# Projection phase: the normalised rows and the high transposed columns kept by ScalarE copies instead of DMAs, with semaphores and SP waits reworked

A Trainium2 kernel in raw Bass, reviewed for correctness before it was run.

## The reference

~~~python
import numpy as np
import jax
import jax.numpy as jnp
def _softmax(x, axis=-1):
    return jax.nn.softmax(x, axis=axis)
def _gelu(x):
    return jax.nn.gelu(x, approximate=True)
def _silu(x):
    return jax.nn.silu(x)
def _sigmoid(x):
    return jax.nn.sigmoid(x)
def _layernorm(x, axis=-1, eps=1e-05):
    m = jnp.mean(x, axis=axis, keepdims=True)
    v = jnp.var(x, axis=axis, keepdims=True)
    return (x - m) / jnp.sqrt(v + eps)
def _scatter_add(tgt, idx, src, axis=0):
    return tgt.at[idx].add(src)
def _segment_sum(src, seg, n):
    return jax.ops.segment_sum(src, seg, n)
kernel_name = 'mk_recurrent_d1_jaxref_r8_f1a464'
def setup_inputs(seed: int=0):
    np.random.seed(seed)
    _w = jnp.asarray
    def _L0_attn_setup():
        import jax, jax.numpy as jnp
        import numpy as np
        HIDDEN = 256
        HEADS = 16
        HEAD_DIM = HIDDEN // HEADS
        NEG = -10000000000.0
        key = jax.random.key(seed)
        k1, k2, k3 = jax.random.split(key, 3)
        x = jax.random.normal(k1, (2, 256, HIDDEN), dtype=jnp.float32)
        w_qkv = jax.random.normal(k2, (HIDDEN, 3 * HIDDEN), dtype=jnp.float32) / np.sqrt(HIDDEN)
        w_out = jax.random.normal(k3, (HIDDEN, HIDDEN), dtype=jnp.float32) / np.sqrt(HIDDEN)
        return {'x': x, 'w_qkv': w_qkv, 'w_out': w_out}
    _L0_attn_in = _L0_attn_setup()
    def _L0_ffn_setup():
        import jax, jax.numpy as jnp
        import numpy as np
        N_BLOCKS = 6
        DIM = 256
        HIDDEN = 4 * DIM
        LN_EPS = 1e-05
        W_SCALE = 0.02
        def _block(x, w1, b1, w2, b2):
            h = jax.nn.gelu(jnp.einsum('bsd,hd->bsh', x, w1) + b1, approximate=False)
            return jnp.einsum('bsh,dh->bsd', h, w2) + b2 + x
        def _layernorm(x, g, b):
            mu = jnp.mean(x, axis=-1, keepdims=True)
            var = jnp.mean(jnp.square(x - mu), axis=-1, keepdims=True)
            return (x - mu) * jax.lax.rsqrt(var + LN_EPS) * g + b
        key = jax.random.key(seed)
        ks = jax.random.split(key, 4)
        x = jax.random.normal(ks[0], (4, 256, DIM), dtype=jnp.float32)
        W1 = jax.random.normal(ks[1], (N_BLOCKS, HIDDEN, DIM), dtype=jnp.float32) * W_SCALE
        B1 = jnp.zeros((N_BLOCKS, HIDDEN), dtype=jnp.float32)
        W2 = jax.random.normal(ks[2], (N_BLOCKS, DIM, HIDDEN), dtype=jnp.float32) * W_SCALE
        B2 = jnp.zeros((N_BLOCKS, DIM), dtype=jnp.float32)
        LN_G = jnp.ones((N_BLOCKS - 1, DIM), dtype=jnp.float32)
        LN_B = jnp.zeros((N_BLOCKS - 1, DIM), dtype=jnp.float32)
        return {'x': x, 'W1': W1, 'B1': B1, 'W2': W2, 'B2': B2, 'LN_G': LN_G, 'LN_B': LN_B}
    _L0_ffn_in = _L0_ffn_setup()
    _d = {'L0_attn_x': _L0_attn_in['x'], 'L0_attn_w_qkv': _L0_attn_in['w_qkv'], 'L0_attn_w_out': _L0_attn_in['w_out'], 'L0_ffn_W1': _L0_ffn_in['W1'], 'L0_ffn_B1': _L0_ffn_in['B1'], 'L0_ffn_W2': _L0_ffn_in['W2'], 'L0_ffn_B2': _L0_ffn_in['B2'], 'L0_ffn_LN_G': _L0_ffn_in['LN_G'], 'L0_ffn_LN_B': _L0_ffn_in['LN_B']}
    _x0 = _d['L0_attn_x']
    _d['L0_attn_x'] = jax.random.normal(jax.random.fold_in(jax.random.key(seed), 1), (4, 1024, 256), dtype=_x0.dtype)
    del _x0
    return _d
def reference(L0_attn_x, L0_attn_w_qkv, L0_attn_w_out, L0_ffn_W1, L0_ffn_B1, L0_ffn_W2, L0_ffn_B2, L0_ffn_LN_G, L0_ffn_LN_B):
    def _L0_attn_ref(x, w_qkv, w_out):
        import jax, jax.numpy as jnp
        import numpy as np
        HIDDEN = 256
        HEADS = 16
        HEAD_DIM = HIDDEN // HEADS
        NEG = -10000000000.0
        b, s, _ = x.shape
        qkv = x @ w_qkv
        qkv = qkv.reshape(b, s, 3, HEADS, HEAD_DIM)
        q, k, v = (qkv[:, :, 0], qkv[:, :, 1], qkv[:, :, 2])
        scale = jnp.sqrt(jnp.float32(HEAD_DIM)).astype(x.dtype)
        q = q / scale
        scores = jnp.einsum('bqhd,bkhd->bhqk', q, k)
        causal_mask = jnp.arange(s)[:, None] >= jnp.arange(s)[None, :]
        scores = jnp.where(causal_mask[None, None], scores, NEG)
        attn = jax.nn.softmax(scores, axis=-1)
        out = jnp.einsum('bhqk,bkhd->bqhd', attn, v).reshape(b, s, HIDDEN)
        return out @ w_out
    def _L0_ffn_ref(x, W1, B1, W2, B2, LN_G, LN_B):
        import jax, jax.numpy as jnp
        import numpy as np
        N_BLOCKS = 6
        DIM = 256
        HIDDEN = 4 * DIM
        LN_EPS = 1e-05
        W_SCALE = 0.02
        def _block(x, w1, b1, w2, b2):
            h = jax.nn.gelu(jnp.einsum('bsd,hd->bsh', x, w1) + b1, approximate=False)
            return jnp.einsum('bsh,dh->bsd', h, w2) + b2 + x
        def _layernorm(x, g, b):
            mu = jnp.mean(x, axis=-1, keepdims=True)
            var = jnp.mean(jnp.square(x - mu), axis=-1, keepdims=True)
            return (x - mu) * jax.lax.rsqrt(var + LN_EPS) * g + b
        for i in range(N_BLOCKS):
            x = _block(x, W1[i], B1[i], W2[i], B2[i])
            if i < N_BLOCKS - 1:
                x = _layernorm(x, LN_G[i], LN_B[i])
        return x
    x = L0_attn_x
    xn = _layernorm(x, axis=-1)
    s = _L0_attn_ref(xn, L0_attn_w_qkv, L0_attn_w_out)
    g = _silu(_L0_ffn_ref(xn, L0_ffn_W1, L0_ffn_B1, L0_ffn_W2, L0_ffn_B2, L0_ffn_LN_G, L0_ffn_LN_B))
    x = x + s * g
    return x
_drawn_inputs = setup_inputs
def setup_inputs(seed=0):
    import zlib
    import numpy as np
    out = dict(_drawn_inputs(seed))
    spreads = {'L0_ffn_B1': (0.0, 0.8),
     'L0_ffn_B2': (0.0, 0.363),
     'L0_ffn_LN_G': (1.0, 0.568),
     'L0_ffn_LN_B': (0.0, 0.443)}
    factors = {}
    for name, (base, spread) in spreads.items():
        noise = np.random.default_rng([zlib.crc32(name.encode()), seed]).standard_normal(out[name].shape)
        drawn = base * np.exp(spread * noise) if base else spread * noise
        out[name] = jnp.asarray(drawn.astype(out[name].dtype))
    for name, factor in factors.items():
        out[name] = (out[name] * factor).astype(out[name].dtype)
    return out
~~~

## The kernel before

This version passed the check below.

Parts that the change does not touch are left out, as marked.

~~~python
from contextlib import ExitStack
import concourse.bass as bass
from concourse import mybir
F32 = mybir.dt.float32
F32R = mybir.dt.float32r
BF16 = mybir.dt.bfloat16
ALU = mybir.AluOpType
ACT = mybir.ActivationFunctionType
AX_X = mybir.AxisListType.X
P = 128
BATCH, SEQ, DIM = 4, 1024, 256
TOK = BATCH * SEQ
HEADS, HD = 16, 16
HALVES = DIM // P
GT = 512
TILES = GT // P
GROUPS = TOK // GT
PAIRS = GROUPS // 2
BLOCKS = 6
HID = 4 * DIM
CH = HID // P
EPS = 1e-5
HG = 4
QT = SEQ // P
BANK = 512
PARTS = 3
STACK = 6 * HD
ROWS = STACK + PARTS
EARLY = 10
TURN = 6
DVE_COLUMN, DVE_START = 2.5, 150
ACT_COLUMN, ACT_START = 2.0, 500
TO_OTHER, TO_TENSOR = 600, 380
OUT_DMAS = HG
NEG = -1.0e30
class Bufs:
    def __init__(self, nc, ctx):
        self.nc, self.ctx = nc, ctx
    def sb(self, name, shape, dt=F32):
        return self.ctx.enter_context(self.nc.sbuf_tensor(name, shape, dt))
    def ps(self, name, shape, dt=F32):
        return self.ctx.enter_context(self.nc.psum_tensor(name, shape, dt))
    def sem(self, name):
        return self.ctx.enter_context(self.nc.semaphore(name))
def wait_apart(eng, sem, value, passed):
    eng.wait_ge(sem, value)
    eng.sem_inc(passed, 1)
def project(nc, x, wqkv, scratch, keep):
    qd, kd, vd = scratch["q"], scratch["k"], scratch["v"]
    xth, xtl, xres, y, ident = keep["xth"], keep["xtl"], keep["xres"], keep["y"], keep["ident"]
    with ExitStack() as ctx:
        b = Bufs(nc, ctx)
        xin = [b.sb(f"p_xin{u}", [P, TILES, DIM]) for u in range(2)]
        w_raw = b.sb("p_w_raw", [P, HALVES, 3 * DIM])
        wh = b.sb("p_wh", [P, HALVES, 3 * DIM], F32R)
        wl = b.sb("p_wl", [P, HALVES, 3 * DIM], F32R)
        gth = [b.sb(f"p_gth{u}", [P, HALVES, GT], F32R) for u in range(2)]
        gtl = [b.sb(f"p_gtl{u}", [P, HALVES, GT], F32R) for u in range(2)]
        part = [b.sb(f"p_part{m}", [P, PARTS, GT], BF16) for m in range(4)]
        rest = [b.sb(f"p_rest{m}", [P, GT]) for m in range(4)]
        vout = [b.sb(f"p_vout{u}", [P, TILES, DIM]) for u in range(2)]
        stats = [b.sb(f"p_stats{u}", [P, TILES, 6]) for u in range(2)]
        mv = [b.sb(f"p_mv{u}", [P, TILES, 2]) for u in range(2)]
        var = [b.sb(f"p_var{u}", [P, TILES]) for u in range(2)]
        rstd = [b.sb(f"p_rstd{u}", [P, TILES]) for u in range(2)]
        tr_ps = b.ps("p_tr_ps", [P, HALVES, GT])
        qk_ps = [b.ps(f"p_qk_ps{m}", [P, GT]) for m in range(4)]
        v_ps = b.ps("p_v_ps", [P, TILES, DIM])
        w_loaded, w_high, w_split = b.sem("p_w_loaded"), b.sem("p_w_high"), b.sem("p_w_split")
        x_loaded = [b.sem(f"p_x_loaded{u}") for u in range(2)]
        stats_done, mean_done, var_ready = b.sem("p_stats_done"), b.sem("p_mean_done"), b.sem("p_var_ready")
        rstd_ready, normed = b.sem("p_rstd_ready"), b.sem("p_normed")
        xres_stored = [b.sem(f"p_xres_stored{u}") for u in range(2)]
        gt_stored = [b.sem(f"p_gt_stored{u}") for u in range(2)]
        transposed, high_done, low_done = b.sem("p_transposed"), b.sem("p_high_done"), b.sem("p_low_done")
        qk_done, part0_done, rest_done = b.sem("p_qk_done"), b.sem("p_part0_done"), b.sem("p_rest_done")
        part1_done, part2_done = b.sem("p_part1_done"), b.sem("p_part2_done")
        part_stored = [b.sem(f"p_part_stored{m}") for m in range(4)]
        v_done, v_copied = b.sem("p_v_done"), b.sem("p_v_copied")
        v_stored = [b.sem(f"p_v_stored{u}") for u in range(2)]
        ident_ready = b.sem("p_ident_ready")
        half_ready, passed = b.sem("p_half_ready"), b.sem("p_passed")
        block = ctx.enter_context(nc.Block())
        def pairs(eng, body):
            with eng.Fori(0, PAIRS - 1) as p:
                body(p, False)
            body(PAIRS - 1, True)
        @block.sync
        def _(sp):
            xg = x.rearrange("(g j p) d -> g p j d", p=P, j=TILES)
            def load_x(g, u):
                sp.dma_start(xin[u][:], xg[g]).then_inc(x_loaded[u], 16)
            load_x(0, 0)
            sp.dma_start(w_raw[:], wqkv.rearrange("(c p) n -> p c n", p=P)).then_inc(w_loaded, 16)
            load_x(1, 1)
            def keep_rows(g, u):
                sp.wait_ge(normed, g + 3)
                sp.dma_start(xres[:, bass.ds(TILES * g, TILES), :], y[u][:]).then_inc(xres_stored[u], 16)
            def keep_columns(g, u):
                sp.wait_ge(low_done, g + 2)
                sp.dma_start(xth[:, :, bass.ds(GT * g, GT)].bitcast(F32), gth[u][:].bitcast(F32)).then_inc(gt_stored[u], 16)
                sp.dma_start(xtl[:, :, bass.ds(GT * g, GT)].bitcast(F32), gtl[u][:].bitcast(F32)).then_inc(gt_stored[u], 16)
            def store(g, m):
                sp.wait_ge(part2_done, 4 * g + m + 5)
                rows = (qd if m < 2 else kd)[P * (m % 2):P * (m % 2) + P]
                sp.dma_start(rows[:, :, bass.ds(GT * g, GT)], part[m][:]).then_inc(part_stored[m], 16)
            keep_rows(0, 0)
            load_x(2, 0)
            keep_columns(0, 0)
            def body(p, left):
                for u in range(2):
                    g = 2 * p + u
                    more = left > 0 or u == 0
                    if more:
                        keep_rows(g + 1, 1 - u)
                    if left > u:
                        load_x(g + 3, 1 - u)
                    store(g, 0)
                    if more:
                        keep_columns(g + 1, 1 - u)
                    for m in range(1, 4):
                        store(g, m)
                    sp.wait_ge(v_copied, g + 2)
                    sp.dma_start(vd.rearrange("(g j p) d -> g p j d", p=P, j=TILES)[g], vout[u][:]).then_inc(v_stored[u], 16)
            with sp.Fori(0, PAIRS - 2) as p:
                body(p, 2)
            body(PAIRS - 2, 1)
            body(PAIRS - 1, 0)
            for u in range(2):
                sp.wait_ge(xres_stored[u], 16 * (PAIRS + 1))
                sp.wait_ge(gt_stored[u], 32 * (PAIRS + 1))
                sp.wait_ge(v_stored[u], 16 * (PAIRS + 1))
            for m in range(4):
                sp.wait_ge(part_stored[m], 16 * (GROUPS + 1))
        @block.gpsimd
        def _(pool):
            nc.gpsimd.memset(ident[:], 0.0).then_inc(ident_ready, 1)
            nc.gpsimd.memset(keep["mhalf"][:], -0.5).then_inc(half_ready, 1)
            pool.wait_ge(ident_ready, 1)
            nc.gpsimd.affine_select(out=ident[:], in_=ident[:], compare_op=ALU.not_equal, fill=1.0,
                                    base=0, pattern=[[-1, P]], channel_multiplier=1).then_inc(ident_ready, 1)
            pool.wait_ge(half_ready, 1)
            pool.sem_inc(part2_done, 4)
            def inverse(g, u):
                pool.wait_ge(var_ready, g + 1)
                nc.gpsimd.tensor_tensor(rstd[u][:], var[u][:], keep["mhalf"][:], ALU.pow).then_inc(rstd_ready, 1)
            def split_last(g, m):
                pool.wait_ge(part1_done, 4 * g + m + 1)
                nc.gpsimd.tensor_tensor(part[m][:, 2, :], rest[m][:], part[m][:, 1, :], ALU.subtract).then_inc(part2_done, 1)
            inverse(0, 0)
            inverse(1, 1)
            def body(p, last):
                for u in range(2):
                    g = 2 * p + u
                    for m in range(4):
                        split_last(g, m)
                        if m == 1 and not last:
                            inverse(g + 2, u)
            pairs(pool, body)
        @block.vector
        def _(dve):
            dve.sem_inc(normed, 2)
            dve.sem_inc(low_done, 1)
            dve.sem_inc(rest_done, 4)
            def statistics(g, u, n):
                dve.wait_ge(x_loaded[u], 16 * n)
                for j in range(TILES):
                    i = nc.vector.bn_stats(stats[u][:, j, :], xin[u][:, j, :])
                i.then_inc(stats_done, 1)
                wait_apart(dve, stats_done, g + 1, passed)
                for j in range(TILES):
                    i = nc.vector.bn_aggr(mv[u][:, j, :], stats[u][:, j, :])
                i.then_inc(mean_done, 1)
                dve.wait_ge(mean_done, g + 1)
                nc.vector.tensor_scalar(var[u][:], mv[u][:, :, 1], EPS, None, ALU.add).then_inc(var_ready, 1)
            def norm(g, u, n):
                dve.wait_ge(transposed, g + 1)
                dve.wait_ge(xres_stored[u], 16 * n)
                dve.wait_ge(rstd_ready, g + 1)
                for j in range(TILES):
                    i = nc.vector.tensor_scalar(y[u][:, j, :], xin[u][:, j, :], mv[u][:, j, 0:1],
                                                rstd[u][:, j:j + 1], ALU.subtract, ALU.mult)
                i.then_inc(normed, 1)
            def low(g, u):
                dve.wait_ge(high_done, g + 1)
                nc.vector.tensor_tensor(gtl[u][:], tr_ps[:], gth[u][:].bitcast(F32), ALU.subtract).then_inc(low_done, 1)
            def split_rest(g, m):
                dve.wait_ge(part0_done, 4 * g + m + 1)
                dve.wait_ge(part2_done, 4 * g + m + 1)
                nc.vector.scalar_tensor_tensor(rest[m][:], qk_ps[m][:], 0.25 if m < 2 else 1.0,
                                               part[m][:, 0, :], ALU.mult, ALU.subtract).then_inc(rest_done, 1)
            statistics(0, 0, 1)
            norm(0, 0, 1)
            dve.wait_ge(w_loaded, 16)
            nc.vector.tensor_copy(wh[:], w_raw[:]).then_inc(w_high, 1)
            low(0, 0)
            dve.wait_ge(w_high, 1)
            nc.vector.tensor_tensor(wl[:], w_raw[:], wh[:].bitcast(F32), ALU.subtract).then_inc(w_split, 1)
            statistics(1, 1, 1)
            def body(p, last):
                for u in range(2):
                    g = 2 * p + u
                    more = not (last and u == 1)
                    if more:
                        norm(g + 1, 1 - u, p + 1 + u)
                    split_rest(g, 0)
                    split_rest(g, 1)
                    if not last:
                        statistics(g + 2, u, p + 2)
                    if more:
                        low(g + 1, 1 - u)
                    split_rest(g, 2)
                    split_rest(g, 3)
            pairs(dve, body)
        @block.scalar
        def _(act):
            act.sem_inc(v_copied, 1)
            for u in range(2):
                act.sem_inc(xres_stored[u], 16)
                act.sem_inc(gt_stored[u], 32)
                act.sem_inc(v_stored[u], 16)
            for m in range(4):
                act.sem_inc(part_stored[m], 16)
            def high(g, u, n):
                act.wait_ge(transposed, g + 3)
                act.wait_ge(v_done, g + 1)
                act.wait_ge(gt_stored[u], 32 * n)
                nc.scalar.activation(gth[u][:], tr_ps[:], ACT.Copy).then_inc(high_done, 1)
            def part0(g, m):
                act.wait_ge(qk_done, 4 * g + m + 1)
                act.wait_ge(part_stored[m], 16 * g + 16)
                nc.scalar.activation(part[m][:, 0, :], qk_ps[m][:], ACT.Copy,
                                     scale=0.25 if m < 2 else 1.0).then_inc(part0_done, 1)
            def part1(g, m):
                act.wait_ge(rest_done, 4 * g + m + 5)
                nc.scalar.activation(part[m][:, 1, :], rest[m][:], ACT.Copy).then_inc(part1_done, 1)
            high(0, 0, 1)
            def body(p, last):
                for u in range(2):
                    g = 2 * p + u
                    part0(g, 0)
                    part0(g, 1)
                    part1(g, 0)
                    if not (last and u == 1):
                        high(g + 1, 1 - u, p + 1 + u)
                    part1(g, 1)
                    part0(g, 2)
                    part0(g, 3)
                    part1(g, 2)
                    part1(g, 3)
                    act.wait_ge(v_done, g + 3)
                    act.wait_ge(v_stored[u], 16 * p + 16)
                    nc.scalar.activation(vout[u][:], v_ps[:], ACT.Copy).then_inc(v_copied, 1)
            pairs(act, body)
        @block.tensor
        def _(pe):
            pe.sem_inc(transposed, 2)
            pe.sem_inc(v_done, 2)
            pe.wait_ge(ident_ready, 2)
            def transpose(g, u):
                pe.wait_ge(normed, g + 3)
                pe.wait_ge(low_done, g + 1)
                for c in range(HALVES):
                    for j in range(TILES):
                        i = nc.tensor.transpose(tr_ps[:, c, j * P:(j + 1) * P], y[u][:, j, c * P:(c + 1) * P], ident[:])
                i.then_inc(transposed, 1)
            transpose(0, 0)
            pe.wait_ge(w_split, 1)
            def body(p, last):
                for u in range(2):
                    g = 2 * p + u
                    pe.wait_ge(low_done, g + 2)
                    for m in range(4):
                        if m == 2 and not (last and u == 1):
                            transpose(g + 1, 1 - u)
                        pe.wait_ge(rest_done, 4 * g + m + 1)
                        cols = slice(P * m, P * m + P)
                        for c in range(HALVES):
                            for w, t in ((wh, gth), (wh, gtl), (wl, gth)):
                                i = nc.tensor.matmul(qk_ps[m][:], w[:, c, cols], t[u][:, c, :],
                                                     start=(c == 0 and w is wh and t is gth),
                                                     stop=(c == HALVES - 1 and w is wl))
                        i.then_inc(qk_done, 1)
                    pe.wait_ge(v_copied, g + 1)
                    for j in range(TILES):
                        for c in range(HALVES):
                            for t, w in ((gth, wh), (gth, wl), (gtl, wh)):
                                first = c == 0 and t is gth and w is wh
                                i = nc.tensor.matmul(v_ps[:, j, :], t[u][:, c, j * P:(j + 1) * P],
                                                     w[:, c, 2 * DIM:3 * DIM], start=(first and j % 2 == 0),
                                                     stop=(c == HALVES - 1 and t is gtl), skip_group_check=True)
                    i.then_inc(v_done, 1)
            pairs(pe, body)
def mlp(nc, w1t, w2t, b1, b2, ln_g, ln_b, scratch, keep):
    fd = scratch["f"]
    xth, xtl, xres, y, ident = keep["xth"], keep["xtl"], keep["xres"], keep["y"], keep["ident"]
    SLOTS = BLOCKS * GROUPS
    with ExitStack() as ctx:
        b = Bufs(nc, ctx)
        raw1 = [b.sb(f"m_raw1{u}", [P, HALVES, P]) for u in range(2)]
        raw2 = [b.sb(f"m_raw2{u}", [P, DIM]) for u in range(2)]
        w1h = [b.sb(f"m_w1h{u}", [P, HALVES, HID], F32R) for u in range(2)]
        w1l = [b.sb(f"m_w1l{u}", [P, HALVES, HID], F32R) for u in range(2)]
        w2h = [b.sb(f"m_w2h{u}", [P, CH, DIM], F32R) for u in range(2)]
        w2l = [b.sb(f"m_w2l{u}", [P, CH, DIM], F32R) for u in range(2)]
        b1s = [b.sb(f"m_b1s{u}", [P, CH]) for u in range(2)]
        b2s = [b.sb(f"m_b2s{u}", [P, 1, DIM]) for u in range(2)]
        lng = [b.sb(f"m_lng{u}", [P, DIM]) for u in range(2)]
        lnb = [b.sb(f"m_lnb{u}", [P, DIM]) for u in range(2)]
        hid = [b.sb(f"m_hid{k}", [P, GT]) for k in range(2)]
        hidh = [b.sb(f"m_hidh{k}", [P, GT], F32R) for k in range(4)]
        hidl = [b.sb(f"m_hidl{k}", [P, GT], F32R) for k in range(4)]
        stats = b.sb("m_stats", [P, TILES, 6])
        mv = b.sb("m_mv", [P, TILES, 2])
        var = b.sb("m_var", [P, TILES])
        rstd = b.sb("m_rstd", [P, TILES])
        h_ps = [b.ps(f"m_h_ps{k}", [P, GT]) for k in range(2)]
        y_ps = [b.ps(f"m_y_ps{u}", [P, TILES, DIM]) for u in range(2)]
        tr_ps = b.ps("m_tr_ps", [P, HALVES, GT])
        raw_loaded = [b.sem(f"m_raw_loaded{u}") for u in range(2)]
        bias_loaded = [b.sem(f"m_bias_loaded{u}") for u in range(2)]
        ln_loaded = [b.sem(f"m_ln_loaded{u}") for u in range(2)]
        w_high, w_split = b.sem("m_w_high"), b.sem("m_w_split")
        w1_done, gelu_done, low_done = b.sem("m_w1_done"), b.sem("m_gelu_done"), b.sem("m_low_done")
        w2_done, y_added, b2_added = b.sem("m_w2_done"), b.sem("m_y_added"), b.sem("m_b2_added")
        stats_done, mean_done, var_ready = b.sem("m_stats_done"), b.sem("m_mean_done"), b.sem("m_var_ready")
        rstd_ready, scaled, x_ready = b.sem("m_rstd_ready"), b.sem("m_scaled"), b.sem("m_x_ready")
        transposed, xth_done, xtl_done = b.sem("m_transposed"), b.sem("m_xth_done"), b.sem("m_xtl_done")
        xres_done, passed = b.sem("m_xres_done"), b.sem("m_passed")
        f_stored = [b.sem(f"m_f_stored{u}") for u in range(2)]
        block = ctx.enter_context(nc.Block())
        class Slot:
            def __init__(s, i, gp, u, par, nth, kind, first):
# ... lines 334 to 342 left out
                s.first = first
                s.final = kind == "last" and not s.seam
                s.more = kind != "last"
        def sweep(eng, slot, begin=None):
            def one(i, par, nth, kind):
                if begin:
                    begin(i, par, nth, kind)
                for u in range(2):
                    slot(Slot(i, 0, u, par, nth, kind, True))
                with eng.Fori(1, PAIRS) as gp:
                    for u in range(2):
                        slot(Slot(i, gp, u, par, nth, kind, False))
            one(0, 0, 1, "first")
            with eng.Fori(0, (BLOCKS - 2) // 2) as q:
                one(2 * q + 1, 1, q + 1, "middle")
                one(2 * q + 2, 0, q + 2, "middle")
            one(BLOCKS - 1, 1, BLOCKS // 2, "last")
        @block.sync
        def _(sp):
            w1v = w1t.rearrange("i (c p) h -> i p c h", p=P)
            def load_raw(i, g, u):
                sp.dma_start(raw1[u][:], w1v[i][:, :, bass.ds(P * g, P)]).then_inc(raw_loaded[u], 16)
                sp.dma_start(raw2[u][:], w2t[i, bass.ds(P * g, P), :]).then_inc(raw_loaded[u], 16)
            def load_bias(i, par):
                sp.dma_start(b1s[par][:], b1[i]).then_inc(bias_loaded[par], 16)
                sp.dma_start(b2s[par][:, 0, :], b2[bass.ds(i, 1), :].broadcast_to([P, DIM])).then_inc(bias_loaded[par], 16)
            for g in range(GROUPS):
                if g >= 2:
# ... lines 371 to 374 left out
            def begin(i, par, nth, kind):
                if kind == "last":
                    return
                if kind == "middle":
                    sp.wait_ge(x_ready, GROUPS * i - 7)
                sp.dma_start(lng[par][:], ln_g[bass.ds(i, 1), :].broadcast_to([P, DIM])).then_inc(ln_loaded[par], 16)
                sp.dma_start(lnb[par][:], ln_b[bass.ds(i, 1), :].broadcast_to([P, DIM])).then_inc(ln_loaded[par], 16)
            def slot(s):
                if s.more:
                    piece = GROUPS * (s.i + 1) + s.g
                    sp.wait_ge(w_split, piece - 1)
# ... lines 386 to 397 left out
            for u in range(2):
                sp.wait_ge(f_stored[u], 16 * (PAIRS + 1))
        @block.gpsimd
        def _(pool):
            def slot(s):
                if not s.start:
                    add_b2(s.t, s.epar, 1 - s.u)
                    if not s.final:
                        pool.wait_ge(var_ready, s.t)
                        nc.gpsimd.tensor_tensor(rstd[:], var[:], keep["mhalf"][:], ALU.pow).then_inc(rstd_ready, 1)
# ... lines 408 to 416 left out
        def _(act):
            act.preload_act_table(ACT.Gelu)
            act.sem_inc(gelu_done, 2)
            act.sem_inc(xres_done, 1)
            for u in range(2):
                act.sem_inc(f_stored[u], 16)
            def begin(i, par, nth, kind):
                act.wait_ge(bias_loaded[par], 32 * nth)
            def slot(s):
                for k in range(CH):
                    n = CH * s.t + k
                    act.wait_ge(w1_done, n + 1)
                    act.wait_ge(low_done, n + 1)
                    nc.scalar.activation(hid[k % 2][:], h_ps[k % 2][:], ACT.Gelu, bias=b1s[s.par][:, k:k + 1])
                    act.wait_ge(w2_done, n + 1)
# ... lines 432 to 434 left out
                act.wait_ge(transposed, s.t + 1)
                nc.scalar.activation(xth[:, :, bass.ds(GT * s.eg, GT)], tr_ps[:], ACT.Copy).then_inc(xth_done, 1)
                act.wait_ge(x_ready, s.t + 1)
                nc.scalar.activation(xres[:, bass.ds(TILES * s.eg, TILES), :], y[1 - s.u][:], ACT.Copy).then_inc(xres_done, 1)
            sweep(act, slot, begin)
        @block.vector
        def _(dve):
            dve.sem_inc(low_done, 2)
            dve.sem_inc(y_added, 2)
            dve.sem_inc(x_ready, 1)
            def split_weights(i, g, u, par, nth):
                piece = GROUPS * i + g
                cols = bass.ds(P * g, P)
                dve.wait_ge(raw_loaded[u], 32 * nth)
                nc.vector.tensor_copy(w1h[par][:, :, cols], raw1[u][:])
                nc.vector.tensor_copy(w2h[par][:, bass.ds(g, 1), :].squeeze(1), raw2[u][:]).then_inc(w_high, 1)
                dve.wait_ge(w_high, piece + 1)
                nc.vector.tensor_tensor(w1l[par][:, :, cols], raw1[u][:], w1h[par][:, :, cols].bitcast(F32), ALU.subtract)
                nc.vector.tensor_tensor(w2l[par][:, bass.ds(g, 1), :].squeeze(1), raw2[u][:], w2h[par][:, bass.ds(g, 1), :].squeeze(1).bitcast(F32),
                                        ALU.subtract).then_inc(w_split, 1)
            for g in range(2):
                split_weights(0, g, g % 2, 0, 1)
            def add_y(t, eg, yu):
                dve.wait_ge(w2_done, CH * t + 4)
                nc.vector.tensor_tensor(y[yu][:], y_ps[yu][:], xres[:, bass.ds(TILES * eg, TILES), :],
                                        ALU.add).then_inc(y_added, 1)
            def slot(s):
                epilogue = not (s.start or s.final)
                if not s.start:
                    if s.kind == "last" and not s.first:
                        dve.wait_ge(f_stored[1 - s.u], 16 * s.gp + 16 * s.u)
                        dve.wait_ge(transposed, GROUPS * (BLOCKS - 1) + 1)
                        dve.wait_ge(xres_done, GROUPS * (BLOCKS - 1) + 1)
                    elif not s.second:
                        dve.wait_ge(transposed, s.t - 1)
                        dve.wait_ge(xres_done, s.t - 1)
                    add_y(s.t, s.eg, 1 - s.u)
                yy = y[1 - s.u]
                for k in range(CH):
                    n = CH * s.t + k
                    dve.wait_ge(gelu_done, n + 3)
                    nc.vector.tensor_tensor(hidl[k % 4][:], hid[k % 2][:], hidh[k % 4][:].bitcast(F32),
                                            ALU.subtract).then_inc(low_done, 1)
                    if k == 1 and epilogue:
                        dve.wait_ge(b2_added, s.t)
# ... lines 480 to 495 left out
                    if s.start and k < GROUPS - 2:
                        split_weights(0, k + 2, k % 2, 0, k // 2 + 2)
                    if k == (7 if s.start else 4) and s.more:
                        split_weights(s.i + 1, s.g, s.u, 1 - s.par, 4 * (s.i + 1) + s.gp + 1)
                    if k == 5 and epilogue:
# ... lines 501 to 506 left out
                if epilogue:
                    cols = bass.ds(GT * s.eg, GT)
                    dve.wait_ge(xth_done, s.t)
                    nc.vector.tensor_tensor(xtl[:, :, cols], tr_ps[:], xth[:, :, cols].bitcast(F32),
                                            ALU.subtract).then_inc(xtl_done, 1)
            sweep(dve, slot)
            dve.wait_ge(f_stored[1], 16 * PAIRS)
            add_y(SLOTS, GROUPS - 1, 1)
        @block.tensor
        def _(pe):
# ... lines 517 to 521 left out
            def slot(s):
                tokens = bass.ds(GT * s.g, GT)
                def up(k):
                    if s.start:
                        pe.wait_ge(w_split, k + 1)
                    pe.wait_ge(gelu_done, CH * s.t + k + 1)
                    for c in range(HALVES):
                        for w, x in ((w1h, xth), (w1h, xtl), (w1l, xth)):
                            i = nc.tensor.matmul(h_ps[k % 2][:], w[s.par][:, c, k * P:(k + 1) * P], x[:, c, tokens],
                                                 start=(c == 0 and w is w1h and x is xth), stop=(c == HALVES - 1 and w is w1l))
                    i.then_inc(w1_done, 1)
                def down(k):
                    pe.wait_ge(low_done, CH * s.t + k + 3)
                    if k == 0:
                        pe.wait_ge(y_added, s.t + 1)
# ... lines 537 to 544 left out
                for k in range(CH):
                    up(k)
                    if k >= 2:
                        down(k - 2)
                if not (s.start or s.final):
                    pe.wait_ge(x_ready, s.t + 1)
                    if not s.second:
                        pe.wait_ge(xtl_done, s.t - 1)
                    for c in range(HALVES):
                        for j in range(TILES):
                            i = nc.tensor.transpose(tr_ps[:, c, j * P:(j + 1) * P],
                                                    y[1 - s.u][:, j, c * P:(c + 1) * P], ident[:])
                    i.then_inc(transposed, 1)
# ... lines 558 to 573 left out
def attend(nc, scratch):
    qd, kd, vd, od = scratch["q"], scratch["k"], scratch["v"], scratch["o"]
    N_GROUPS = BATCH * HG
    PIECES = max_pieces()
    NP = len(PIECES)
    UNITS = score_units()
    NU = len(UNITS)
    CHAIN = 5
    LAST_OF = {kt: max(n for n, unit in enumerate(UNITS) if unit[0] == kt) for kt in range(QT)}
    FIRST_OF = {kt: min(n for n, unit in enumerate(UNITS) if unit[0] == kt) for kt in range(QT)}
    with ExitStack() as ctx:
# ... lines 585 to 606 left out
        st_done, exp_done, masked, av_done = b.sem("a_st_done"), b.sem("a_exp_done"), b.sem("a_masked"), b.sem("a_av_done")
        o_copied, pool_passed, sp_passed = b.sem("a_o_copied"), b.sem("a_pool_passed"), b.sem("a_sp_passed")
        o_stored = [b.sem(f"a_o_stored{u}") for u in range(2)]
        block = ctx.enter_context(nc.Block())
# ... lines 611 to 634 left out
        def _(sp):
            def load(bt, hg):
                seq = bass.ds(SEQ * bt, SEQ)
                for dst, src, order in ((qs, qd, (0, 0, 0, 1, 1, 2)), (ks, kd, (0, 1, 2, 0, 1, 0))):
                    for r, part in enumerate(order):
# ... lines 640 to 649 left out
            def store_o(n, bt, hg):
                wait_apart(sp, o_copied, n + 2, sp_passed)
                for j in range(HG):
                    sp.dma_start(od[hg, j, :, bass.ds(SEQ * bt, SEQ)],
                                 oout[hg % 2][2 * HD * j:2 * HD * j + HD + 1, :]).then_inc(o_stored[hg % 2], 16)
            load(0, 0)
            load(0, 1)
            store_max(0, 0)
            def body(bt, hg, before, follow):
                n = HG * bt + hg
                if follow == 2:
                    if before:
                        wait_apart(sp, av_done, QT * n - 4, sp_passed)
                    wait_apart(sp, v_ready, n + 1, sp_passed)
                    load(bt + (hg + 2) // HG, (hg + 2) % HG)
                if before:
# ... lines 666 to 705 left out
        def _(act):
# ... lines 707 to 720 left out
            def copy_o(n, u, nth):
                act.wait_ge(av_done, QT * n + QT + 2)
                act.wait_ge(o_stored[u], 16 * OUT_DMAS * nth)
                nc.scalar.activation(oout[u][:], o_ps[:], ACT.Copy).then_inc(o_copied, 1)
            groups(act, body)
            copy_o(N_GROUPS - 1, 1, N_GROUPS // 2)
        @block.vector
        def _(dve):
# ... lines 729 to 753 left out
            def copy_turned(n, hg):
                dve.wait_ge(nmt_done, n + 2)
                dve.wait_ge(nm_stored, 16 * PARTS * n + 16)
                nc.vector.tensor_copy(nmt[:], turned(hg)).then_inc(nmt_ready, 1)
            def early(n, hg, more):
                for p in range(EARLY):
                    if p == TURN:
                        copy_turned(n, hg)
                    if more:
                        piece_max(n + 1, hg + 1, p)
                    if p < CHAIN:
# ... lines 765 to 776 left out
        def _(pe):
            pe.sem_inc(av_done, 2)
            pe.sem_inc(nmt_done, 1)
            def piece(n, hg, p):
# ... lines 781 to 786 left out
                for j in range(heads):
                    i = nc.tensor.matmul(to[:, j, :], qs[hg % HG][0:STACK, first + j, qt * P:(qt + 1) * P],
                                         ks[hg % HG][0:STACK, first + j, half * BANK:half * BANK + keys], start=True, stop=not diagonal)
                    if diagonal:
                        i = nc.tensor.matmul(to[:, j, keys - P:keys], identb[:], maskb[:], start=False, stop=True)
                i.then_inc(piece_done, 1)
            def transpose_max(n, hg, more):
                pe.wait_ge(nm_ready, n + 1)
                if more:
# ... lines 796 to 881 left out
def combine(nc, x, wout, out, scratch, keep):
    od, fd = scratch["o"], scratch["f"]
    ident = keep["ident"]
    N = TOK // P
    S = 8
    R = HD + 1
    with ExitStack() as ctx:
# ... lines 889 to 928 left out
        def _(sp):
            sp.dma_start(wo_raw[:], wout.rearrange("(c p) n -> p c n", p=P)).then_inc(w_loaded, 16)
            def body(k, i, s, nth):
# ... lines 932 to 938 left out
                if k == 1 and s % 2 == 1:
                    sp.wait_ge(added, i + S + 1)
                    sp.dma_start(out[bass.ds(P * i - P, 2 * P), :].rearrange("(t p) d -> p t d", p=P), res[c][:]).then_inc(stored[c], 16)
            steps(sp, (0, S - 1), body)
            for c in range(S // 2):
# ... lines 944 to 953 left out
        def _(act):
# ... lines 955 to 957 left out
            def body(k, i, s, nth):
# ... lines 959 to 962 left out
                else:
                    act.wait_ge(back_done, i + 1)
                    act.wait_ge(proj_done, i + 1)
                    nc.scalar.activation(onh[s][:], b_ps[s % 2][:], ACT.Copy).then_inc(high_done, 1)
            steps(act, (0, 1), body)
        @block.vector
        def _(dve):
# ... lines 970 to 976 left out
            def body(k, i, s, nth):
# ... lines 978 to 983 left out
                elif k == 1:
                    dve.wait_ge(high_done, i + 1)
                    nc.vector.tensor_tensor(onl[s][:], b_ps[s % 2][:], onh[s][:].bitcast(F32), ALU.subtract).then_inc(low_done, 1)
                else:
                    dve.wait_ge(proj_done, i + S + 1)
# ... lines 989 to 993 left out
        def _(pe):
            pe.sem_inc(proj_done, S)
            pe.wait_ge(w_split, 1)
            def body(k, i, s, nth):
# ... lines 998 to 1005 left out
                elif k == 1:
                    pe.wait_ge(divided, i + 3)
                    pe.wait_ge(low_done, i + 1)
                    for c in range(HALVES):
                        n = nc.tensor.transpose(b_ps[u][:, c, :], on[s][:, c * P // HD:(c + 1) * P // HD, :].rearrange("p h d -> p (h d)"), ident[:])
                    n.then_inc(back_done, 1)
                else:
                    pe.wait_ge(low_done, i + 3)
                    pe.wait_ge(mixed, i + S - 1)
                    for c in range(HALVES):
# ... lines 1016 to 1020 left out
def gated_block(nc, x, wqkv, wout, w1t, b1, w2t, b2, ln_g, ln_b, out):
    scratch = {
        "q": nc.dram_tensor("q_parts", [DIM, PARTS, TOK], BF16, kind="Internal").ap(),
        "k": nc.dram_tensor("k_parts", [DIM, PARTS, TOK], BF16, kind="Internal").ap(),
        "v": nc.dram_tensor("values", [TOK, DIM], F32, kind="Internal").ap(),
        "f": nc.dram_tensor("mlp_out", [TOK, DIM], F32, kind="Internal").ap(),
        "o": nc.dram_tensor("attention_t", [HG, HG, HD + 1, TOK], F32, kind="Internal").ap(),
# ... lines 1028 to 1043 left out
def kernel(L0_attn_x, L0_attn_w_qkv, L0_attn_w_out, L0_ffn_W1, L0_ffn_B1, L0_ffn_W2, L0_ffn_B2, L0_ffn_LN_G, L0_ffn_LN_B):
# ... lines 1045 to 1060 left out
    args = [nc.dram_tensor(k, v.shape, mybir.dt.from_np(v.dtype), kind="ExternalInput").ap() for k, v in arrays.items()]
    out = nc.dram_tensor("out", [TOK, DIM], F32, kind="ExternalOutput").ap()
# ... lines 1063 to 1066 left out
~~~

## The change

The projection phase must leave in SBUF for the MLP the normalised rows `xres`, and the high and low transposed columns `xth` and `xtl`. The change drops the SBUF-to-SBUF DMAs for `xres` and `xth`. ScalarE writes `xres` from `y` in `keep_rows`, and writes `xth` straight from `tr_ps` beside `gth` in `high`; only `xtl` still travels by DMA. Counters `xres_done`, `xth_done` and `gtl_stored` replace the old DMA semaphores, and SP takes most of its waits through `wait_apart`.

~~~diff
--- before.py
+++ after.py
@@ -69,18 +69,19 @@
         w_loaded, w_high, w_split = b.sem("p_w_loaded"), b.sem("p_w_high"), b.sem("p_w_split")
         x_loaded = [b.sem(f"p_x_loaded{u}") for u in range(2)]
         stats_done, mean_done, var_ready = b.sem("p_stats_done"), b.sem("p_mean_done"), b.sem("p_var_ready")
         rstd_ready, normed = b.sem("p_rstd_ready"), b.sem("p_normed")
-        xres_stored = [b.sem(f"p_xres_stored{u}") for u in range(2)]
-        gt_stored = [b.sem(f"p_gt_stored{u}") for u in range(2)]
+        xres_done, xth_done = b.sem("p_xres_done"), b.sem("p_xth_done")
+        gtl_stored = [b.sem(f"p_gtl_stored{u}") for u in range(2)]
         transposed, high_done, low_done = b.sem("p_transposed"), b.sem("p_high_done"), b.sem("p_low_done")
         qk_done, part0_done, rest_done = b.sem("p_qk_done"), b.sem("p_part0_done"), b.sem("p_rest_done")
         part1_done, part2_done = b.sem("p_part1_done"), b.sem("p_part2_done")
         part_stored = [b.sem(f"p_part_stored{m}") for m in range(4)]
         v_done, v_copied = b.sem("p_v_done"), b.sem("p_v_copied")
         v_stored = [b.sem(f"p_v_stored{u}") for u in range(2)]
         ident_ready = b.sem("p_ident_ready")
         half_ready, passed = b.sem("p_half_ready"), b.sem("p_passed")
+        sp_passed = b.sem("p_sp_passed")
         block = ctx.enter_context(nc.Block())
         def pairs(eng, body):
             with eng.Fori(0, PAIRS - 1) as p:
                 body(p, False)
@@ -92,44 +93,38 @@
                 sp.dma_start(xin[u][:], xg[g]).then_inc(x_loaded[u], 16)
             load_x(0, 0)
             sp.dma_start(w_raw[:], wqkv.rearrange("(c p) n -> p c n", p=P)).then_inc(w_loaded, 16)
             load_x(1, 1)
-            def keep_rows(g, u):
-                sp.wait_ge(normed, g + 3)
-                sp.dma_start(xres[:, bass.ds(TILES * g, TILES), :], y[u][:]).then_inc(xres_stored[u], 16)
-            def keep_columns(g, u):
-                sp.wait_ge(low_done, g + 2)
-                sp.dma_start(xth[:, :, bass.ds(GT * g, GT)].bitcast(F32), gth[u][:].bitcast(F32)).then_inc(gt_stored[u], 16)
-                sp.dma_start(xtl[:, :, bass.ds(GT * g, GT)].bitcast(F32), gtl[u][:].bitcast(F32)).then_inc(gt_stored[u], 16)
+            def keep_low(g, u):
+                wait_apart(sp, low_done, g + 2, sp_passed)
+                sp.dma_start(xtl[:, :, bass.ds(GT * g, GT)].bitcast(F32), gtl[u][:].bitcast(F32)).then_inc(gtl_stored[u], 16)
             def store(g, m):
-                sp.wait_ge(part2_done, 4 * g + m + 5)
+                wait_apart(sp, part2_done, 4 * g + m + 5, sp_passed)
                 rows = (qd if m < 2 else kd)[P * (m % 2):P * (m % 2) + P]
                 sp.dma_start(rows[:, :, bass.ds(GT * g, GT)], part[m][:]).then_inc(part_stored[m], 16)
-            keep_rows(0, 0)
+            sp.wait_ge(normed, 3)
             load_x(2, 0)
-            keep_columns(0, 0)
+            keep_low(0, 0)
             def body(p, left):
                 for u in range(2):
                     g = 2 * p + u
                     more = left > 0 or u == 0
-                    if more:
-                        keep_rows(g + 1, 1 - u)
                     if left > u:
+                        wait_apart(sp, normed, g + 4, sp_passed)
                         load_x(g + 3, 1 - u)
                     store(g, 0)
                     if more:
-                        keep_columns(g + 1, 1 - u)
+                        keep_low(g + 1, 1 - u)
                     for m in range(1, 4):
                         store(g, m)
-                    sp.wait_ge(v_copied, g + 2)
+                    wait_apart(sp, v_copied, g + 2, sp_passed)
                     sp.dma_start(vd.rearrange("(g j p) d -> g p j d", p=P, j=TILES)[g], vout[u][:]).then_inc(v_stored[u], 16)
             with sp.Fori(0, PAIRS - 2) as p:
                 body(p, 2)
             body(PAIRS - 2, 1)
             body(PAIRS - 1, 0)
             for u in range(2):
-                sp.wait_ge(xres_stored[u], 16 * (PAIRS + 1))
-                sp.wait_ge(gt_stored[u], 32 * (PAIRS + 1))
+                sp.wait_ge(gtl_stored[u], 16 * (PAIRS + 1))
                 sp.wait_ge(v_stored[u], 16 * (PAIRS + 1))
             for m in range(4):
                 sp.wait_ge(part_stored[m], 16 * (GROUPS + 1))
         @block.gpsimd
@@ -174,16 +169,18 @@
                 dve.wait_ge(mean_done, g + 1)
                 nc.vector.tensor_scalar(var[u][:], mv[u][:, :, 1], EPS, None, ALU.add).then_inc(var_ready, 1)
             def norm(g, u, n):
                 dve.wait_ge(transposed, g + 1)
-                dve.wait_ge(xres_stored[u], 16 * n)
+                dve.wait_ge(xres_done, g + 1)
                 dve.wait_ge(rstd_ready, g + 1)
                 for j in range(TILES):
                     i = nc.vector.tensor_scalar(y[u][:, j, :], xin[u][:, j, :], mv[u][:, j, 0:1],
                                                 rstd[u][:, j:j + 1], ALU.subtract, ALU.mult)
                 i.then_inc(normed, 1)
-            def low(g, u):
+            def low(g, u, n):
                 dve.wait_ge(high_done, g + 1)
+                dve.wait_ge(v_done, g + 1)
+                dve.wait_ge(gtl_stored[u], 16 * n)
                 nc.vector.tensor_tensor(gtl[u][:], tr_ps[:], gth[u][:].bitcast(F32), ALU.subtract).then_inc(low_done, 1)
             def split_rest(g, m):
                 dve.wait_ge(part0_done, 4 * g + m + 1)
                 dve.wait_ge(part2_done, 4 * g + m + 1)
@@ -192,9 +189,9 @@
             statistics(0, 0, 1)
             norm(0, 0, 1)
             dve.wait_ge(w_loaded, 16)
             nc.vector.tensor_copy(wh[:], w_raw[:]).then_inc(w_high, 1)
-            low(0, 0)
+            low(0, 0, 1)
             dve.wait_ge(w_high, 1)
             nc.vector.tensor_tensor(wl[:], w_raw[:], wh[:].bitcast(F32), ALU.subtract).then_inc(w_split, 1)
             statistics(1, 1, 1)
             def body(p, last):
@@ -207,48 +204,54 @@
                     split_rest(g, 1)
                     if not last:
                         statistics(g + 2, u, p + 2)
                     if more:
-                        low(g + 1, 1 - u)
+                        low(g + 1, 1 - u, p + 1 + u)
                     split_rest(g, 2)
                     split_rest(g, 3)
             pairs(dve, body)
         @block.scalar
         def _(act):
             act.sem_inc(v_copied, 1)
+            act.sem_inc(xres_done, 2)
             for u in range(2):
-                act.sem_inc(xres_stored[u], 16)
-                act.sem_inc(gt_stored[u], 32)
+                act.sem_inc(gtl_stored[u], 16)
                 act.sem_inc(v_stored[u], 16)
             for m in range(4):
                 act.sem_inc(part_stored[m], 16)
-            def high(g, u, n):
+            def high(g, u):
                 act.wait_ge(transposed, g + 3)
                 act.wait_ge(v_done, g + 1)
-                act.wait_ge(gt_stored[u], 32 * n)
                 nc.scalar.activation(gth[u][:], tr_ps[:], ACT.Copy).then_inc(high_done, 1)
+                nc.scalar.activation(xth[:, :, bass.ds(GT * g, GT)], tr_ps[:], ACT.Copy).then_inc(xth_done, 1)
+            def keep_rows(g, u):
+                act.wait_ge(normed, g + 3)
+                nc.scalar.activation(xres[:, bass.ds(TILES * g, TILES), :], y[u][:], ACT.Copy).then_inc(xres_done, 1)
             def part0(g, m):
                 act.wait_ge(qk_done, 4 * g + m + 1)
                 act.wait_ge(part_stored[m], 16 * g + 16)
                 nc.scalar.activation(part[m][:, 0, :], qk_ps[m][:], ACT.Copy,
                                      scale=0.25 if m < 2 else 1.0).then_inc(part0_done, 1)
             def part1(g, m):
                 act.wait_ge(rest_done, 4 * g + m + 5)
                 nc.scalar.activation(part[m][:, 1, :], rest[m][:], ACT.Copy).then_inc(part1_done, 1)
-            high(0, 0, 1)
+            keep_rows(0, 0)
+            high(0, 0)
             def body(p, last):
                 for u in range(2):
                     g = 2 * p + u
                     part0(g, 0)
                     part0(g, 1)
                     part1(g, 0)
                     if not (last and u == 1):
-                        high(g + 1, 1 - u, p + 1 + u)
+                        high(g + 1, 1 - u)
                     part1(g, 1)
                     part0(g, 2)
                     part0(g, 3)
                     part1(g, 2)
                     part1(g, 3)
+                    if not (last and u == 1):
+                        keep_rows(g + 1, 1 - u)
                     act.wait_ge(v_done, g + 3)
                     act.wait_ge(v_stored[u], 16 * p + 16)
                     nc.scalar.activation(vout[u][:], v_ps[:], ACT.Copy).then_inc(v_copied, 1)
             pairs(act, body)
@@ -259,8 +262,9 @@
             pe.wait_ge(ident_ready, 2)
             def transpose(g, u):
                 pe.wait_ge(normed, g + 3)
                 pe.wait_ge(low_done, g + 1)
+                pe.wait_ge(xth_done, g)
                 for c in range(HALVES):
                     for j in range(TILES):
                         i = nc.tensor.transpose(tr_ps[:, c, j * P:(j + 1) * P], y[u][:, j, c * P:(c + 1) * P], ident[:])
                 i.then_inc(transposed, 1)
~~~

## The check

The check is the build for the chip, then a run in the instruction-level simulator with its race detector on. The run must end, and the outputs must be finite and agree with the reference within bounds. The ways it can end:

A. it passes
B. a data race: two accesses to the same memory (SBUF, PSUM or DRAM) that nothing orders, a PSUM bank conflict among them
C. a semaphore race: a wait that different increments can meet, or an increment or clear that is not ordered with a wait and can change what the wait sees
D. deadlock or hang: instructions wait on each other for ever, whether the build finds the cycle, the simulator stops, or the run times out
E. NaN or inf turns up in an output or on the way
F. wrong values: finite, but they differ from the reference by more than the check allows
G. a read of memory that was never written or still holds another tile's data, or an access out of bounds
H. the build refuses the kernel: no space, an operand or instruction that the hardware rules do not allow, or a check of the builder such as low-precision accumulation
I. the chip stops the program with an error

## The review, before the run

Constants: GROUPS = 8, PAIRS = 4. `tr_ps` is [128, 2, 512] fp32, so two PSUM banks.

**`tr_ps`, the riskiest buffer.** PE writes it, and three instructions now read it. `high` issues the `gth` copy with `.then_inc(high_done, 1)`, then a second ACT copy, `xth[...] <- tr_ps[:]`, with `.then_inc(xth_done, 1)`. On VectorE, `low` waits for `high_done >= g + 1`, `v_done` and `gtl_stored`, then reads the whole of `tr_ps`.
- `high_done` fires when the first ACT copy ends, just as the second may start.
- Nothing orders the second copy with `low`. `low` never waits for `xth_done`, and ACT does not wait for `low_done` between its two copies.
- Each read covers 1024 fp32 columns per partition, about 1 µs on either engine, so the overlap is easily reached.
- Both are reads, so the values are not in doubt as plain dataflow. But the Trainium skill's PSUM page says ScalarE and VectorE reading one bank and quadrant together is a collision, read against read included.
- In the code shown, the other two-engine PSUM reads are ordered: `split_rest` waits for `part0_done`, the MLP's `xtl` subtraction waits for `xth_done`, and `combine`'s `onl` subtraction waits for `high_done`. The old `high`/`low` pair was ordered too, because ACT read only once.

PE's overwrite is safe. `transpose(g)` waits for `low_done >= g+1` (`low(g-1)`) and `xth_done >= g` (the `xth` copy of g-1). For g = 0 the wait for 0 is trivial.

**`y`.** `xres_done` starts at 2 and is g+3 after `keep_rows(g)`. `norm(g)` waits for g+1, which is `keep_rows(g-2)`. `transposed >= g+1` covers `transpose(g-2)`. Safe.

**`gtl`.** `gtl_stored[u]` starts at 16. `low(2p+1,1,p+1)` needs 16(p+1), the initial value plus p stores. `low(2p+2,0,p+2)` needs 16(p+2), the initial value plus p+1 stores. The next store needs that same `low`, so the count cannot run ahead. `v_done >= g+1` covers PE's reads of group g-2. The final wait of 80 equals 16 plus four stores. ACT's initial increment precedes the first DMA increment through `high_done`, then `low_done`.

**`gth`.** No DMA reads it any more. `v_done` covers the matmuls of g-2. `low(g-2)` precedes `high(g)` through `low_done` and `transposed`. Safe.

**`xin`.** `load_x(2,0)` follows `normed >= 3`, which is `norm(0)`. `load_x(g+3)` follows g+4, which is `norm(g+1)`. Loads cover groups 0 to 7 once each, and `keep_low` does the same.

**End of phase.** The last `xth_done` (8) and `xres_done` (10) have no waiter. Both copies for group 7 precede the last two `vout` copies on ACT, and SP waits for the final `v_copied` of 9.

**Deadlock.** Start: `norm(0)`, `keep_rows(0)`, `transpose(0)`, `high(0)`, `low(0)`; the initial values satisfy every first wait. In steady state `norm(g+1)` needs `keep_rows(g-1)`, which ACT issued at the end of its trip g-2. For its new wait, `transpose(g+1)` needs only the `xth` copy of g. There is no cycle. `wait_apart` only adds an unread counter.

**Shapes, dtypes, numerics.** The MLP issues the same `xth` and `xres` copies with the same slices. The largest column slice ends at 7·512 + 512 = 4096. `xth` gets the same F32R rounding as `gth`, so high plus low stays consistent.

The least trusted place is the second copy in `high` against `low`. The remaining doubt is whether the detector flags two reads of one bank.

Chances: A 32, B 59, C 3, D 2, E 0.5, F 1, G 0.5, H 1.5, I 0.5.

Forecast: B

## The result

The version failed with a data race.

~~~text
PsumBankConflict: PSUM bank conflict (core 0): DVE READ(p_tr_ps) and the earlier Activation READ(p_tr_ps) both use PSUM bank 0, partitions 0-31, and nothing orders them: the earlier instruction is Activation instruction #3 and engine DVE is only synchronized with Activation instructions through #2. Two engines may not access one 2048-byte PSUM bank within the same 32-partition quadrant at the same time, reads included and whether or not their bytes overlap (here partitions 0-127 on Activation and 0-127 on DVE): the bank is one single-ported RAM per partition and the hardware does not arbitrate. On trn2 the NEFF runs to completion and NRT reports TRAINIUM_NC_ERROR_TYPE_PSUM_COLLISION (NRT_EXEC_COMPLETED_WITH_ERR, code 1004), a colliding read can return corrupted data and a colliding Activation or DVE write is mostly dropped; measured for every pairing of a PE write, an Activation read or write and a DVE read or write in one block, clean across quadrants and across banks. Order the two with a semaphore wait, or put them on different banks. (neuron-cc's scheduler fences such pairs, in a pass concourse does not run; Tile serializes the accesses to each PSUM bank.)
Prior Instruction I-563 : ACT Activation out=[dt.float32r@xth_set:[[8192, 128], [4096, 2], [1, 512]]] in=[dt.float32@p_tr_ps_set:[[1024, 128], [1, 1024]], 0, 1, 0] func=ActivationFunctionType.Copy  update:S[p_xth_done]++1
Current Instruction I-378 : DVE TensorTensor wait:S[p_gtl_stored0]>=16 out=[dt.float32r@p_gtl0_set:[[1024, 128], [1, 1024]]] in=[dt.float32@p_tr_ps_set:[[1024, 128], [1, 1024]], dt.float32@p_gth0_set:[[1024, 128], [1, 1024]]] op=AluOpType.subtract  update:S[p_low_done]++1
~~~

## The repair

A later version passed the same check. Against the failing version:

~~~diff
--- before.py
+++ after.py
@@ -207,69 +207,74 @@
                     if more:
                         low(g + 1, 1 - u, p + 1 + u)
                     split_rest(g, 2)
                     split_rest(g, 3)
             pairs(dve, body)
         @block.scalar
         def _(act):
             act.sem_inc(v_copied, 1)
             act.sem_inc(xres_done, 2)
+            act.sem_inc(xth_done, 2)
             for u in range(2):
                 act.sem_inc(gtl_stored[u], 16)
                 act.sem_inc(v_stored[u], 16)
             for m in range(4):
                 act.sem_inc(part_stored[m], 16)
             def high(g, u):
                 act.wait_ge(transposed, g + 3)
                 act.wait_ge(v_done, g + 1)
+                act.wait_ge(xth_done, g + 1)
                 nc.scalar.activation(gth[u][:], tr_ps[:], ACT.Copy).then_inc(high_done, 1)
-                nc.scalar.activation(xth[:, :, bass.ds(GT * g, GT)], tr_ps[:], ACT.Copy).then_inc(xth_done, 1)
+            def keep_high(g, u):
+                act.wait_ge(high_done, g + 1)
+                nc.scalar.activation(xth[:, :, bass.ds(GT * g, GT)], gth[u][:].bitcast(F32), ACT.Copy).then_inc(xth_done, 1)
             def keep_rows(g, u):
                 act.wait_ge(normed, g + 3)
                 nc.scalar.activation(xres[:, bass.ds(TILES * g, TILES), :], y[u][:], ACT.Copy).then_inc(xres_done, 1)
             def part0(g, m):
                 act.wait_ge(qk_done, 4 * g + m + 1)
                 act.wait_ge(part_stored[m], 16 * g + 16)
                 nc.scalar.activation(part[m][:, 0, :], qk_ps[m][:], ACT.Copy,
                                      scale=0.25 if m < 2 else 1.0).then_inc(part0_done, 1)
             def part1(g, m):
                 act.wait_ge(rest_done, 4 * g + m + 5)
                 nc.scalar.activation(part[m][:, 1, :], rest[m][:], ACT.Copy).then_inc(part1_done, 1)
             keep_rows(0, 0)
             high(0, 0)
+            keep_high(0, 0)
             def body(p, last):
                 for u in range(2):
                     g = 2 * p + u
                     part0(g, 0)
                     part0(g, 1)
                     part1(g, 0)
                     if not (last and u == 1):
                         high(g + 1, 1 - u)
                     part1(g, 1)
                     part0(g, 2)
                     part0(g, 3)
                     part1(g, 2)
                     part1(g, 3)
                     if not (last and u == 1):
                         keep_rows(g + 1, 1 - u)
+                        keep_high(g + 1, 1 - u)
                     act.wait_ge(v_done, g + 3)
                     act.wait_ge(v_stored[u], 16 * p + 16)
                     nc.scalar.activation(vout[u][:], v_ps[:], ACT.Copy).then_inc(v_copied, 1)
             pairs(act, body)
         @block.tensor
         def _(pe):
             pe.sem_inc(transposed, 2)
             pe.sem_inc(v_done, 2)
             pe.wait_ge(ident_ready, 2)
             def transpose(g, u):
                 pe.wait_ge(normed, g + 3)
                 pe.wait_ge(low_done, g + 1)
-                pe.wait_ge(xth_done, g)
                 for c in range(HALVES):
                     for j in range(TILES):
                         i = nc.tensor.transpose(tr_ps[:, c, j * P:(j + 1) * P], y[u][:, j, c * P:(c + 1) * P], ident[:])
                 i.then_inc(transposed, 1)
             transpose(0, 0)
             pe.wait_ge(w_split, 1)
             def body(p, last):
                 for u in range(2):
                     g = 2 * p + u
~~~

## Which parts matter

Each of these was run through the same check:

- the repair without its part at lines 266 to 266 (from `pe.wait_ge(xth_done, g)`) of the failing version: passed the check
- only the part of the repair at lines 224 to 225 (from `nc.scalar.activation(gth[u][:], tr_ps[:], ACT.Copy).then_inc(high_done`) of the failing version: deadlocked ("DeadlockException: Deadlock detected! / simulate(): machine quiescent with 7 timeline(s) still parked — deadlock: /   core 0 I-276: parked on SemWait { wait: SyncWait { sync_type: semaphore, id: 107, ant_name: Some("p_var_ready"), wait_mode: sem_ge_imm, wait_value: Some(2), wait_reg: None }, receive_overhead_ns: 35 }")
- the repair without its part at lines 216 to 216 (from `for u in range(2):`) of the failing version: deadlocked ("DeadlockException: Deadlock detected! / simulate(): machine quiescent with 8 timeline(s) still parked — deadlock: /   core 0 I-276: parked on SemWait { wait: SyncWait { sync_type: semaphore, id: 107, ant_name: Some("p_var_ready"), wait_mode: sem_ge_imm, wait_value: Some(2), wait_reg: None }, receive_overhead_ns: 35 }")
- the repair without its part at lines 239 to 239 (from `def body(p, last):`) of the failing version: read memory that it had not written, or went out of bounds ("RuntimeError: Attempt to read data for sbuf tensor xth (id: 8) accessed memory that's uninitialized")
- the repair without its part at lines 254 to 254 (from `act.wait_ge(v_done, g + 3)`) of the failing version: deadlocked ("DeadlockException: Deadlock detected! / simulate(): machine quiescent with 7 timeline(s) still parked — deadlock: /   core 0 I-15261: parked on SemWait { wait: SyncWait { sync_type: semaphore, id: 116, ant_name: Some("p_low_done"), wait_mode: sem_ge_reg, wait_value: None, wait_reg: Some("PE_tmp_861") }, receive_overhead_ns: 12 }")
- only the part of the repair at lines 216 to 216 (from `for u in range(2):`) of the failing version: failed with a data race, as before

## Why

**The fault.** In `high`, ScalarE reads `tr_ps` twice. The first copy writes `gth` and carries `.then_inc(high_done, 1)`. The second copy, which the change added, writes `xth[:, :, bass.ds(GT * g, GT)]` and carries `.then_inc(xth_done, 1)`.

On VectorE, `low` waits for `high_done >= g + 1`, `v_done` and `gtl_stored`, then reads all of `tr_ps`. It never waits for `xth_done`. `high_done` therefore frees VectorE while ScalarE still has its second read of the same banks to do.

**The message.** Counting ScalarE's activations from one, `keep_rows(0, 0)` is #1, the `gth` copy is #2 and the `xth` copy is #3. That fits "only synchronized with Activation instructions through #2". The prior instruction writes `xth` and updates `p_xth_done`.

The current instruction waits for `S[p_gtl_stored0]>=16`. Only `low(0, 0, 1)` makes that wait, because every later call on buffer 0 has n = p + 2 and so needs at least 32. The conflict is thus on the first group. By the code every later group repeats it, but the run stopped at the first.

**The cure.** The repair deletes the second `tr_ps` read. `keep_high` copies `xth` from `gth` in SBUF instead, so ScalarE reads `tr_ps` once per group and `high_done` now marks its last use. The conflicting access is gone, so this cures the fault and does not merely silence the check. No run leaves out that part alone; the message and the passing repair decide it.

**The supporting lines.**
- `act.sem_inc(xth_done, 2)` feeds the new `act.wait_ge(xth_done, g + 1)` in `high`. Alone, it leaves the race as before.
- Without it, the order on ScalarE is `high(0, 0)`, then `keep_high(0, 0)`. `high(0, 0)` waits for 1, which only `keep_high` calls later on ScalarE can supply.
- On VectorE, `low(0, 0, 1)` stands before `statistics(1, 1, 1)`. `low` waits for `high_done`, so `var_ready` never reaches 2, and GpSimd's `inverse(1, 1)` is the reported waiter.
- With only the part at 224 to 225, nothing ever increments `xth_done`, and the same chain parks.
- Without `keep_high(0, 0)` the counts still suffice: `high(0, 0)` needs 1 and finds 2, and from g = 1 on `high(g)` needs g + 1 and finds 2 + (g − 1). Group 0 of `xth` is never written, and the read of `xth` is refused.
- Without the call in the loop, `xth_done` stops at 3. On ScalarE, `high(2)` needs 3 and passes; the later `high(3)` needs 4 and stays parked. `low(3)` then never runs, and `low_done` stays at 4. TensorE at g = 3 waits for `low_done >= 5`, which fits the reported wait on `p_low_done`, though its value is not printed.

**No part in it.** Removing `pe.wait_ge(xth_done, g)` is not needed: the repair that keeps this line passed. It guarded a `tr_ps` read that no longer exists.

**Not settled.** The new wait in `high` protects `gth[u]` from being overwritten before `keep_high` of two groups earlier has read it. `keep_high`'s wait on `high_done` orders its read of `gth`. Whether the check needs either wait was not run. A smaller repair would be `dve.wait_ge(xth_done, g + 1)` in `low`: not run.

## On a chip

It would do harm wherever the two reads overlap in time. The Trainium skill's PSUM page reports ScalarE reads against VectorE reads on one bank and quadrant as measured on trn2: the run completes with status 1004, and colliding readers mostly get wrong data. That would damage `xth` or `gtl`; no chip run of this kernel is shown.

## The review in hindsight

The review was right, on the cause and on the letter. The deciding step was to match each reader of `tr_ps` against the increment it hangs on: "`high_done` fires when the first ACT copy ends, just as the second may start", followed by "`low` never waits for `xth_done`". The tool message names that same pair of instructions.

It also did not stop at the harmlessness of two reads as dataflow, but applied the bank rule, which covers reads against reads. Its one stated doubt, whether the detector flags two reads of one bank, is answered by the message: "reads included and whether or not their bytes overlap".

Its clearance of PE's overwrite of `tr_ps` agrees with the code: in the failing version `xth_done >= g` was enough to hold the next transpose behind the second copy.

## What to carry to other kernels

When a change adds a second read of a PSUM tile on one engine, check which instruction carries the semaphore that other engines wait on. If it is still the first read and no other wait covers the second, the second is unordered with them, and on PSUM two reads from different engines on one bank and quadrant already conflict. One remedy that passed here is to read the bank once and make further copies from SBUF. When a new counter gates a loop, count its initial value, its prologue increment and its loop increment separately: leaving out the first or the last deadlocked, and leaving out the prologue copy left memory unwritten.
